# A change to a kernel

A Trainium2 kernel in raw Bass. Each change is traced through the code before it is run; then its result is given, and at the end why.

## The inputs

From the reference program:

~~~python
kernel_name = 'mk_early_fusion_embed_d2_tok_img768_r4_225593'
~~~

The reference program's inputs, by name, type and shape:

~~~text
x: float32 [32, 3, 64, 64]
x_txt: int32 [32, 32]
L0_tok_gamma: float32 [3840]
L0_tok_beta: float32 [3840]
L0_tok_W1: float32 [3840, 384]
L0_tok_b1: float32 [384]
L0_tok_W2: float32 [384, 192]
L0_tok_b2: float32 [192]
L0_txt_basin_coords: float32 [32000, 64]
L0_txt_proj_w: float32 [192, 64]
L0_txt_norm_w: float32 [192]
L0_attn_qkv_w: float32 [576, 192]
L0_attn_qkv_b: float32 [576]
L0_attn_proj_w: float32 [192, 192]
L0_attn_proj_b: float32 [192]
L0_attn_scale: float32 []
L0_attn_riem_scale: float32 []
L0_attn_grass_scale: float32 []
L0_attn_conv_w: float32 [12, 36]
L0_attn_conv_b: float32 [12]
L0_attn_bn_gamma: float32 [12]
L0_attn_bn_beta: float32 [12]
L0_attn_bn_mean: float32 [12]
L0_attn_bn_var: float32 [12]
L0_ffn_f_know: float32 [128, 192, 128]
L0_ffn_r_know: float32 [128, 128, 192]
L0_ffn_W_fk: float32 [192, 64]
L0_ffn_b_fk: float32 [64]
L0_ffn_W_rk: float32 [192, 64]
L0_ffn_b_rk: float32 [64]
L0_ffn_emb_fk: float32 [128, 64]
L0_ffn_emb_rk: float32 [128, 64]
L1_attn_proj_w: float32 [192, 192]
L1_attn_proj_b: float32 [192]
L1_ffn_phi: float32 [192, 64, 1]
L1_ffn_scale: float32 [1]
L1_ffn_w1: float32 [64, 192, 768]
L1_ffn_b1: float32 [64, 768]
L1_ffn_w2: float32 [64, 768, 192]
L1_ffn_b2: float32 [64, 192]
~~~

## The kernel

This version passes the check below. Parts that the changes do not touch are left out, as marked.

~~~python
from contextlib import ExitStack
import numpy as np
import concourse.bass as bass
from concourse import mybir
F32 = mybir.dt.float32
I32 = mybir.dt.int32
U32 = mybir.dt.uint32
ALU = mybir.AluOpType
ACT = mybir.ActivationFunctionType
X = mybir.AxisListType.X
B = 32
SEQ = 48
# ... lines 13 to 15 left out
HALF = 96
# ... lines 17 to 27 left out
RCH = SEQ // 8
NEUR = 128
RANK = 128
# ... lines 31 to 51 left out
def embed(nc, t, h_tok, gathered):
    with ExitStack() as ctx:
        def sb(name, shape, dt=F32):
            return ctx.enter_context(nc.sbuf_tensor(name, shape, dt))
        def pb(name, shape, dt=F32):
            return ctx.enter_context(nc.psum_tensor(name, shape, dt))
# ... lines 58 to 76 left out
        ident = sb("ident", [128, 128])
# ... lines 78 to 91 left out
        psS = [pb(f"psS{i}", [128, 512]) for i in range(4)]
# ... lines 93 to 112 left out
        def _(sp):
# ... lines 114 to 128 left out
        def _(pool):
# ... lines 130 to 135 left out
            nc.gpsimd.memset(ident[:], 0.0).then_inc(consts, 1)
# ... lines 137 to 141 left out
            nc.gpsimd.affine_select(out=ident[:], in_=ident[:], compare_op=ALU.not_equal, fill=1.0, base=0,
# ... lines 143 to 148 left out
        def _(act):
# ... lines 150 to 159 left out
            for stat in range(2):
                act.wait_ge(sums_out, stat + 1)
                for side_ in range(2):
                    for n in range(2):
                        src = psS[2 * side_ + n][:].rearrange("p (y x b) -> p y x b", y=4, x=4)
# ... lines 165 to 177 left out
        def _(pe):
# ... lines 179 to 194 left out
            def sums(stat):
# ... lines 196 to 198 left out
                for side_ in range(2):
                    for n in range(2):
                        last = nc.tensor.matmul(psS[2 * side_ + n][:], half1[:, side_, :],
                                                csum[:, stat, 16 * n:16 * n + 16, :], start=True, stop=True)
                last.then_inc(sums_out, 1)
            def rows_turned(g):
# ... lines 205 to 209 left out
                for i in range(4):
                    last = nc.tensor.transpose(psS[0][0:BASIN, 128 * i:128 * i + 128], rows[:, 4 * g + i, :], ident[:])
                last.then_inc(txT, 1)
            def texts(g):
                pe.wait_ge(s_in, 6 * 16)
                for i in range(4):
# ... lines 216 to 220 left out
                    nc.tensor.matmul(psS[1 + n % 3][:, 0:D], rowsT[:, g, 128 * i:128 * i + 128], projT[:],
# ... lines 222 to 249 left out
            for gh in range(4):
                for m in range(3):
                    last = nc.tensor.matmul(psS[gh][:, 0:D], hid[:, m, 128 * gh:128 * gh + 128], w2[:, m, :],
# ... lines 253 to 255 left out
        def _(v):
# ... lines 257 to 296 left out
            for g in range(2):
                v.wait_ge(txT, g + 1)
                nc.vector.tensor_copy(rowsT[:, g, :], psS[0][0:BASIN, :]).then_inc(txT_sb, 1)
                for i in range(4):
                    n = 4 * g + i
                    v.wait_ge(tx_ps, n + 1)
                    nc.vector.tensor_copy(txt[:, n, :], psS[1 + n % 3][:, 0:D]).then_inc(tx_free, 1)
# ... lines 304 to 354 left out
            for gh in range(4):
                v.wait_ge(img_ps, gh + 1)
                nc.vector.tensor_tensor(img[:, gh, :], psS[gh][:, 0:D], b2[:], ALU.add).then_inc(img_sb, 1)
        scope.close()
        phase.clear()
class Phase:
# ... lines 361 to 365 left out
    def clear(self):
        with self.nc.Block() as block:
            @block.sync
            def _(sp):
# ... lines 370 to 382 left out
def prepare(nc, t, keep, h_tok, m_dram):
    with ExitStack() as ctx:
        def sb(name, shape, dt=F32):
            return ctx.enter_context(nc.sbuf_tensor(name, shape, dt))
        phase = Phase(nc, ctx)
        sem = phase.sem
        h, xT, qkT, fac, ident = keep["h"], keep["xT"], keep["qkT"], keep["fac"], keep["ident"]
# ... lines 390 to 429 left out
        def _(pool):
# ... lines 431 to 440 left out
        def _(sp):
            sp.dma_start(h[:], h_tok.rearrange("(r b) s d -> (b s) r d", b=2)).then_inc(h_in, 16)
            for dst, src in ((wg, "wqk_groups"), (bg, "bqk_groups"), (ident, "ident")):
# ... lines 444 to 450 left out
        def _(pe):
            pe.wait_ge(w_in, 3 * 16)
            for g in range(8):
# ... lines 454 to 457 left out
                for j in range(4):
                    last = nc.tensor.transpose(ps[g % 4][0:HALF, HALF * j:HALF * j + HALF],
                                               xn[:, 4 * r + j, HALF * half:HALF * half + HALF], ident[0:HALF, 0:HALF])
# ... lines 461 to 504 left out
        def _(act):
# ... lines 506 to 565 left out
        def _(v):
# ... lines 567 to 578 left out
                    nc.vector.tensor_tensor(
                        fac[:].rearrange("p m n -> p n m")[:, bass.ds((i * 2 + u) * ROWS, ROWS), :],
                        ps[6 + u][:, 0:ROWS * HALF].rearrange("p (n m) -> p n m", n=ROWS),
                        bg[:].unsqueeze(1).to_broadcast([128, ROWS, HALF]), ALU.add).then_inc(f_sb, 1)
            v.wait_ge(f_sb, STEPS)
            ch = Steps(v, house)
            op = nc.vector
            ch.then(op.memset(Xk[:], 0.0))
            for j in range(HD):
                L, C = SEQ - j, HD - 1 - j
                u = A[:, :, j, j:SEQ]
                sq = tmp[:, 0:NM * L].rearrange("p (m l) -> p m l", m=NM)
                if 0 < j <= SHARED:
                    v.wait_ge(reflected, j)
                ch.then(op.tensor_tensor(sq, u, u, ALU.mult))
                op.tensor_reduce(n2[:], sq, X, ALU.add).then_inc(sq_sum, 1)
                ch.then(op.tensor_scalar(sg[:], A[:, :, j, j], 0.0, 2.0, ALU.is_ge, ALU.mult))
                v.wait_ge(norm_out, j + 1)
                nb = sg
                ch.then(op.scalar_tensor_tensor(out=nb[:], in0=sg[:], scalar=-1.0, in1=nrm[:], op0=ALU.add,
                                                op1=ALU.mult))
                op.tensor_tensor(A[:, :, j, j], A[:, :, j, j], nb[:], ALU.add).then_inc(columns, 1)
                v.wait_ge(columns, j + 1)
                ch.mark(op.tensor_scalar(rinv[:, :, j], nb[:], -1.0, None, ALU.mult))
                if C == 0:
                    ch.wait()
                    continue
                ch.mark(op.tensor_tensor(w2[:], nb[:], A[:, :, j, j], ALU.mult))
                own = VM if j < SHARED else NM
                prod, rest, us, ws = reflection(j, 0, own)
                ch.then(op.tensor_tensor(prod, rest, us, ALU.mult))
                ch.mark(op.tensor_reduce(w[:, 0:own, 0:C], prod, X, ALU.add))
                if j < SHARED:
                    v.wait_ge(prods, j + 1)
                    ch.mark(op.tensor_reduce(w[:, VM:NM, 0:C], reflection(j, VM, NM)[0], X, ALU.add))
                ch.then(op.reciprocal(w2[:], w2[:]))
                op.tensor_tensor(w[:, :, 0:C], w[:, :, 0:C], spread(w2[:], C), ALU.mult).then_inc(coeffs, 1)
                v.wait_ge(coeffs, j + 1)
                ch.then(op.tensor_tensor(prod, us, ws, ALU.mult))
                ch.then(op.tensor_tensor(rest, rest, prod, ALU.subtract))
            ch.then(op.reciprocal(rinv[:], rinv[:]))
            for j in range(HD - 1, -1, -1):
                C = HD - 1 - j
                ch.mark(op.tensor_copy(Xk[:, :, j, j], rinv[:, GH:NM, j]))
                if C == 0:
                    ch.wait()
                    continue
                prod = tmp[:, 0:GH * C * C].rearrange("p (m c i) -> p m c i", m=GH, c=C)
                row = A[:, GH:NM, j + 1:HD, j].unsqueeze(2).to_broadcast([128, GH, C, C])
                ch.then(op.tensor_tensor(prod, Xk[:, :, j + 1:HD, j + 1:HD], row, ALU.mult))
                ch.then(op.tensor_reduce(w[:, 0:GH, 0:C], prod, X, ALU.add, negate=True))
                ch.then(op.tensor_tensor(Xk[:, :, j + 1:HD, j], w[:, 0:GH, 0:C], spread(rinv[:, GH:NM, j], C), ALU.mult))
            for j in range(HD - 1, -1, -1):
                C = HD - 1 - j
                rhs = Xk[:, :, j, :]
                if C:
                    prod = tmp[:, 0:GH * HD * C].rearrange("p (m c i) -> p m c i", m=GH, c=HD)
                    row = A[:, 0:GH, j + 1:HD, j].unsqueeze(2).to_broadcast([128, GH, HD, C])
                    ch.then(op.tensor_tensor(prod, Y[:, :, :, j + 1:HD], row, ALU.mult))
                    ch.then(op.tensor_reduce(w[:, 0:GH, :], prod, X, ALU.add))
                    ch.then(op.tensor_tensor(w[:, 0:GH, :], rhs, w[:, 0:GH, :], ALU.subtract))
                    rhs = w[:, 0:GH, :]
                ch.then(op.tensor_tensor(Y[:, :, :, j], rhs, spread(rinv[:, 0:GH, j], HD), ALU.mult))
            op.tensor_copy(M[:].rearrange("p m a c -> p m c a"), Y[:]).then_inc(m_ready, 1)
            v.wait_ge(n_sb, 6)
            v.wait_ge(c_in, 5 * 16)
            own = rowmask[:].unsqueeze(1).to_broadcast([128, TOK // 8, 8])
            by8 = qn4[:].rearrange("p (c r) -> p c r", r=8)
            ch.then(op.tensor_tensor(by8, by8, own, ALU.mult))
            ch.then(op.tensor_reduce(qn4c[:], by8, X, ALU.add))
        scope.close()
        phase.clear()
def attend(nc, t, keep, m_dram, *to_clear):
    with ExitStack() as ctx:
        def sb(name, shape, dt=F32):
            return ctx.enter_context(nc.sbuf_tensor(name, shape, dt))
        phase = Phase(nc, ctx)
        sem = phase.sem
        qkT, v_all, kn4, qn4c, Mbd, ident, oT = (keep[n] for n in ("qkT", "v_all", "kn4", "qn4c", "Mbd", "ident", "oT"))
        mask6, bv, parity = sb("mask6", [HALF, HEADS_2]), sb("bv", [HALF, 2]), sb("parity", [SEQ, 2, D])
# ... lines 659 to 665 stand in the diff
        QX, GX = sb("QX", [HALF, 2, PAIR, HEADS_2]), sb("GX", [HALF, 2, PAIR, HEADS_2])
        S = [sb(f"S{k}", [128, 2, RCH * SEQ]) for k in range(3)]
        aq, sq, wq = (sb(n, [128, 2, RCH * SEQ]) for n in ("aq", "sq4", "wq"))
        P = sb("P", [HALF, 2, RCH, SEQ])
        mx, rs = sb("mx", [HALF, 2, RCH]), sb("rs", [HALF, 2, 2, RCH])
        pT, vst = sb("pT", [SEQ, 2, SEQ * HEADS]), sb("vst", [SEQ, 2, 2, D])
        psS = ctx.enter_context(nc.psum_tensor("psSc", [128, 2, 2, 512], F32))
        psY = ctx.enter_context(nc.psum_tensor("psY", [128, 2, 512], F32))
        psX = ctx.enter_context(nc.psum_tensor("psX", [128, 2, 512], F32))
        W = RCH * SEQ
        Yv, Tv = psY[0:HALF, :, 0:W], psX[0:SEQ, :, 0:W]
        psA = psY[0:HALF, 1, 0:D].rearrange("p (h n) -> p h n", h=2)
        psO = psX[0:HALF, :, W:W + PAIR]
        names = ("c_in4 m_in zeros cleared dve4 dve4b sk_ps gaps inv_in inv_std mix_set m_st a_ps qx kst gx s_ps s_sq s_g s_k a_sb w_sb s_r y_ps "
                 "z_sb e_sb p_sb t_ps t_sb v_st o_ps o_sb").split()
        q = {n: sem("at_" + n) for n in names}
        scope = ctx.enter_context(ExitStack())
        block = scope.enter_context(nc.Block())
        def has_before(p):
            return not isinstance(p, int) or p > 0
        def pair(a, p, axis_len=PAIR):
            return a[:, :, bass.ds(p * axis_len, axis_len)]
        @block.sync
        def _(sp):
            for dst, src in ((mask6, "mask6"), (mix, "mix"), (bncol, "bncol"), (bv, "bv"), (parity, "parity")):
                sp.dma_start(dst[:], t[src]).then_inc(q["c_in4"], 16)
            for dst, src in ((mixr, "bnrow"), (scl, "scales")):
                sp.dma_start(dst[:], t[src].partition_broadcast(128)).then_inc(q["c_in4"], 16)
            for half in range(2):
                for h in range(HEADS_2):
                    g, m = divmod(HEADS_2 * half + h, GH)
                    sp.dma_start(Mbd[HD * h:HD * h + HD, half, :, HD * h:HD * h + HD],
                                 m_dram[B * g:B * g + B, m].rearrange("b a c -> a b c")).then_inc(q["m_in"], 16)
            sp.wait_ge(q["zeros"], 1)
            for dram in to_clear:
                rows = dram.rearrange("(p r) d -> p (r d)", p=128)
                for n in range(0, rows.shape[1], CLEAR):
                    sp.dma_start(rows[:, n:n + CLEAR], zeros[:]).then_inc(q["cleared"], 16)
            sp.wait_ge(q["cleared"], 16 * sum(dram.shape[0] * dram.shape[1] // (128 * CLEAR) for dram in to_clear))
        @block.gpsimd
        def _(pool):
            def rows_by_head(p):
                if has_before(p):
                    pool.wait_ge(q["sk_ps"], p)
                nc.gpsimd.tensor_tensor(QX[:], spread(pair(qkT[:, 0:2], p), HEADS_2),
                                        mask6[:].unsqueeze(1).unsqueeze(1).to_broadcast([HALF, 2, PAIR, HEADS_2]),
                                        ALU.mult).then_inc(q["qx"], 1)
            def matrices(p):
                if has_before(p):
                    pool.wait_ge(q["a_ps"], p)
                nc.gpsimd.tensor_copy(Mst[:], Mbd[:, :, bass.ds(p * 2, 2), :]).then_inc(q["m_st"], 1)
            def keys_and_norms(p):
                if has_before(p):
                    pool.wait_ge(q["s_ps"], p)
                nc.gpsimd.tensor_copy(kst[:], pair(qkT[:, 2:4], p)).then_inc(q["kst"], 1)
                if has_before(p):
                    pool.wait_ge(q["w_sb"], p)
                nc.gpsimd.tensor_tensor(
                    aq[:].rearrange("p b (c m) -> p b c m", c=RCH),
                    kn4[:, bass.ds(p * PAIR, PAIR)].rearrange("p (b m) -> p b m", b=2).unsqueeze(2).to_broadcast([128, 2, RCH, SEQ]),
                    spread(qn4c[:, bass.ds(p * 2 * RCH, 2 * RCH)].rearrange("p (b c) -> p b c", b=2), SEQ),
                    ALU.add).then_inc(q["a_sb"], 1)
            def values_staged(p):
                if has_before(p):
                    pool.wait_ge(q["o_ps"], p)
                nc.gpsimd.tensor_tensor(vst[:], v_all[:, bass.ds(p * 2, 2), :].unsqueeze(1).to_broadcast([SEQ, 2, 2, D]),
                                        parity[:].unsqueeze(2).to_broadcast([SEQ, 2, 2, D]), ALU.mult).then_inc(q["v_st"], 1)
            def turn(i, last=False):
                keys_and_norms(i + 1)
                values_staged(i)
                if not last:
                    matrices(i + 2)
                    rows_by_head(i + 2)
            nc.gpsimd.memset(zeros[:], 0.0).then_inc(q["zeros"], 1)
            pool.wait_ge(q["c_in4"], 7 * 16)
            pool.wait_ge(q["m_in"], 12 * 16)
            matrices(0)
            rows_by_head(0)
            keys_and_norms(0)
            matrices(1)
            rows_by_head(1)
            turn(0)
            with pool.Fori(0, PAIRS - 3) as i:
                turn(i + 1)
            turn(PAIRS - 2, last=True)
            values_staged(PAIRS - 1)
        @block.tensor
        def _(pe):
            def keys(p):
                pe.wait_ge(q["m_st"], p + 1)
                for half in range(2):
                    for bb in range(2):
                        last = nc.tensor.matmul(psA[:, half, SEQ * bb:SEQ * bb + SEQ], Mst[:, half, bb, :],
                                                qkT[:, half, bass.ds((p * 2 + bb) * SEQ, SEQ)], start=True, stop=True)
                last.then_inc(q["a_ps"], 1)
            def scores(p, kind, bb):
                rows = (QX, GX)[kind]
                if kind == 0 and bb == 0:
                    if has_before(p):
                        pe.wait_ge(q["s_k"], p)
                    pe.wait_ge(q["qx"], p + 1)
                    pe.wait_ge(q["kst"], p + 1)
                if kind == 1 and bb == 0:
                    pe.wait_ge(q["gx"], p + 1)
                for c in range(RCH):
                    for half in range(2):
                        last = nc.tensor.matmul(
                            psS[64 * half:64 * half + SEQ, kind, bb, SEQ * c:SEQ * c + SEQ],
                            rows[:, half, SEQ * bb + 8 * c:SEQ * bb + 8 * c + 8, :].rearrange("p n h -> p (n h)"),
                            kst[:, half, SEQ * bb:SEQ * bb + SEQ], start=True, stop=True)
                if bb:
                    last.then_inc(q["s_ps"] if kind else q["sk_ps"], 1)
            def mixed(p, last_pair=False):
                pe.wait_ge(q["s_g"], p + 1)
                pe.wait_ge(q["s_k"], p + 1)
                if not last_pair:
                    pe.wait_ge(q["gx"], p + 2)
                for k in (0, 2, 1):
                    if k == 1:
                        pe.wait_ge(q["s_r"], p + 1)
                    for bb in range(2):
                        last = nc.tensor.matmul(Yv[:, bb, :], mix[:, k, :], S[k][:, bb, :], start=(k == 0), stop=(k == 1))
                last.then_inc(q["y_ps"], 1)
            def weights_turned(p, bb):
                if bb == 0:
                    if has_before(p):
                        pe.wait_ge(q["o_sb"], p)
                    pe.wait_ge(q["p_sb"], p + 1)
                else:
                    pe.wait_ge(q["t_sb"], p * 2 + 1)
                nc.tensor.transpose(psX[0:HALF, 0, 0:HALF], P[:, bb, 0:2, :].rearrange("p c m -> p (c m)"),
                                    ident[0:HALF, 0:HALF])
                for c in range(1, RCH):
                    last = nc.tensor.transpose(Tv[:, c // 3, HALF * (c % 3):HALF * (c % 3) + HALF], P[:, bb, c, :],
                                               ident[0:HALF, 0:HALF])
                last.then_inc(q["t_ps"], 1)
            def values(p, bb):
                if bb == 0:
                    pe.wait_ge(q["v_st"], p + 1)
                    pe.wait_ge(q["t_sb"], p * 2 + 2)
                    nc.tensor.matmul(psX[0:HALF, 0, W + D:W + D + 1], pT[:, 0, 0:HALF], vst[:, 0, 0, 0:1],
                                     start=True, stop=True)
                for half in range(2):
                    for odd in range(2):
                        for two in range(HEADS_2 // 2):
                            o = HEADS_2 * half + 2 * two + odd
                            last = nc.tensor.matmul(psO[32 * two:32 * two + 32, half, SEQ * bb:SEQ * bb + SEQ],
                                                    vst[:, odd, bb, HALF * half + 32 * two:HALF * half + 32 * two + 32],
                                                    pT[:, bb, o:SEQ * HEADS:HEADS], start=(odd == 0), stop=(odd == 1))
                if bb:
                    last.then_inc(q["o_ps"], 1)
            def turn(i):
                weights_turned(i - 1, 0)
                keys(i + 1)
                weights_turned(i - 1, 1)
                mixed(i)
                values(i - 1, 0)
                values(i - 1, 1)
                scores(i + 1, 0, 0)
# ... lines 825 to 830 stand in the diff
            for kind in range(2):
                for bb in range(2):
                    scores(0, kind, bb)
            keys(1)
            scores(1, 0, 0)
            mixed(0)
            scores(1, 0, 1)
            scores(1, 1, 0)
            scores(1, 1, 1)
            turn(1)
            with pe.Fori(0, PAIRS - 3) as i:
                turn(i + 2)
            for bb in range(2):
                weights_turned(PAIRS - 2, bb)
            mixed(PAIRS - 1, last_pair=True)
            for bb in range(2):
                values(PAIRS - 2, bb)
            for bb in range(2):
                weights_turned(PAIRS - 1, bb)
            for bb in range(2):
                values(PAIRS - 1, bb)
        @block.scalar
        def _(act):
            def first_scores(p):
                act.wait_ge(q["sk_ps"], p + 1)
                nc.scalar.activation(sq[:], psS[:, 0, :, 0:W], ACT.Square, scale=float(np.sqrt(2.0))).then_inc(q["s_sq"], 1)
                nc.scalar.activation(S[0][:], psS[:, 0, :, 0:W], ACT.Copy).then_inc(q["s_k"], 1)
            def grass_scores(p):
                act.wait_ge(q["s_ps"], p + 1)
                nc.scalar.activation(S[2][:], psS[:, 1, :, 0:W], ACT.Square).then_inc(q["s_g"], 1)
            def roots(p):
                act.wait_ge(q["w_sb"], p + 1)
                nc.scalar.activation(S[1][:], wq[:], ACT.Sqrt).then_inc(q["s_r"], 1)
            def exponents(p):
                act.wait_ge(q["z_sb"], p + 1)
                nc.scalar.activation(P[:], P[:], ACT.Exp).then_inc(q["e_sb"], 1)
            def weights_out(p, bb):
                act.wait_ge(q["t_ps"], p * 2 + (bb + 1))
                nc.scalar.activation(pT[:, bb, :].rearrange("p (a n) -> p a n", a=2), Tv, ACT.Copy).then_inc(q["t_sb"], 1)
            def turn(i):
                weights_out(i - 1, 0)
                roots(i)
                weights_out(i - 1, 1)
                finish(i)
            def finish(i):
                exponents(i)
                first_scores(i + 1)
                grass_scores(i + 1)
            act.wait_ge(q["inv_in"], 1)
            act.wait_ge(q["c_in4"], 7 * 16)
            nc.scalar.activation(mixr[:, 1, :], mixr[:, 1, :], ACT.Sqrt, bias=eps[:, 0:1])
            nc.scalar.activation(inv[:, 0:1], bncol[:, 4:5], ACT.Sqrt, bias=eps[0:HALF, 0:1]).then_inc(q["inv_std"], 1)
            first_scores(0)
            grass_scores(0)
            roots(0)
            finish(0)
            with act.Fori(0, PAIRS - 2) as i:
                turn(i + 1)
            weights_out(PAIRS - 2, 0)
            roots(PAIRS - 1)
            weights_out(PAIRS - 2, 1)
            exponents(PAIRS - 1)
            for bb in range(2):
                weights_out(PAIRS - 1, bb)
        @block.vector
        def _(v):
            op = nc.vector
            def grass_rows(p):
                v.wait_ge(q["a_ps"], p + 1)
                op.tensor_tensor(GX[:], spread(psA, HEADS_2),
                                 mask6[:].unsqueeze(1).unsqueeze(1).to_broadcast([HALF, 2, PAIR, HEADS_2]),
                                 ALU.mult).then_inc(q["gx"], 1)
            def riemannian(p, ch):
                v.wait_ge(q["s_sq"], p + 1)
                v.wait_ge(q["a_sb"], p + 1)
                ch.then(op.tensor_tensor(wq[:], aq[:], sq[:], ALU.subtract))
                op.tensor_scalar(wq[:], wq[:], 0.0, 1e-8, ALU.max, ALU.add).then_inc(q["w_sb"], 1)
            def less_max(p, ch):
                v.wait_ge(q["y_ps"], p + 1)
                Y = Yv.rearrange("p b (c m) -> p b c m", c=RCH)
# ... lines 911 to 922 left out
            def outputs(p):
# ... lines 924 to 927 left out
                last.then_inc(q["o_sb"], 1)
            def turn(i, ch):
# ... lines 930 to 935 left out
                assert ch.n == PER
            op.memset(psS[:], 0.0).then_inc(q["gaps"], 1)
# ... lines 938 to 957 left out
            turn(1, Steps(v, q["dve4b"], base=1 + PER))
            with v.Fori(0, PAIRS - 3) as i:
                turn(i + 2, Steps(v, q["dve4b"], base=1 + 2 * PER, turn=i, per=PER))
            ch = Steps(v, q["dve4b"], base=1 + PER * (PAIRS - 1))
# ... lines 962 to 971 left out
def route(nc, t, keep, xn_dram, h_dram, x_slots, scat):
    with ExitStack() as ctx:
        def sb(name, shape, dt=F32):
            return ctx.enter_context(nc.sbuf_tensor(name, shape, dt))
        h, xT, oT, ident = keep["h"], keep["xT"], keep["oT"], keep["ident"]
# ... lines 977 to 1003 left out
        def _(sp):
# ... lines 1005 to 1017 left out
        def _(pe):
# ... lines 1019 to 1030 left out
            nc.tensor.transpose(ps[4][:, 0:128], emb2[:].rearrange("p f d -> p (f d)"), ident[:]).then_inc(q["e_ps"], 1)
            for g in range(8):
# ... lines 1033 to 1038 left out
                for j in range(4):
                    last = nc.tensor.transpose(ps[g % 4][0:HALF, HALF * j:HALF * j + HALF],
                                               sq[:, 4 * r + j, HALF * half:HALF * half + HALF], ident[0:HALF, 0:HALF])
# ... lines 1042 to 1077 left out
            nc.tensor.matmul(ps[6][:, 0:2], ident[:], nbf[:], start=False, stop=True).then_inc(q["en_ps"], 1)
# ... lines 1079 to 1084 left out
        def _(act):
# ... lines 1086 to 1112 left out
        def _(pool):
# ... lines 1114 to 1122 left out
        def _(v):
# ... lines 1124 to 1209 left out
def routed_bank(nc, phase, ctx, keep, psT, psO, banks_free, bank, scat, gath, w_in, w_out, slots_in, slots_out, weights,
# ... lines 1211 to 1219 left out
    def sb(name, shape, dt=F32):
        return ctx.enter_context(nc.sbuf_tensor(f"{name}_b{bank}", shape, dt))
    pos, w4, eid, ident = (keep[n] for n in ("pos", "w4", "eid", "ident"))
# ... lines 1223 to 1232 left out
    def sem(n):
        return phase.sem(f"rd{bank}_{n}")
# ... lines 1235 to 1285 left out
    def tensor(pe):
        def turned(i, p):
            if p % PPG == 0:
                pe.wait_ge(x_ld[p // PPG], i * 16 + 16)
            for j in range(2):
                for c in range(PARTS):
                    last = nc.tensor.transpose(psT[p][0:HW, TILE * (PARTS * j + c):TILE * (PARTS * j + c + 1)],
                                               xb[p // PPG][:, 2 * (p % PPG) + j, HW * c:HW * c + HW], ident[:])
# ... lines 1294 to 1320 left out
        if tail:
            pe.wait_ge(y_sb, TURNS * PPT)
            for g in range(GATHERS):
                pe.wait_ge(unit, g + 1)
                for half in range(2):
                    for i in range(TPG):
                        last = nc.tensor.transpose((psT, psO)[half][g][0:HALF, TILE * i:TILE * i + TILE],
                                                   xnt[:, TPG * g + i, HALF * half:HALF * half + HALF], ident[:])
# ... lines 1329 to 1417 left out
def routed(nc, t, keep, scat, gath, x_slots, f_slots, g_slots, r_slots, h_in, h_out, xn_out, hf, h3):
    with ExitStack() as ctx:
        psT, psO = ([ctx.enter_context(nc.psum_tensor(f"{n}{p}", [128, 512], F32)) for p in range(4)]
# ... lines 1421 to 1424 left out
        restore, _ = routed_bank(nc, phase, ctx, keep, psT, psO, read, 1, scat[1], gath[1], RANK, D, g_slots, r_slots,
# ... lines 1426 to 1429 left out
        def _(pool):
# ... lines 1431 to 1433 left out
        def _(sp):
# ... lines 1435 to 1437 left out
        def _(pe):
# ... lines 1439 to 1441 left out
        def _(act):
# ... lines 1443 to 1445 left out
        def _(v):
# ... lines 1447 to 1450 left out
def slots(nc, t, keep, h_dram, xn_dram, y_dram, out):
    with ExitStack() as ctx:
        def sb(name, shape, dt=F32):
            return ctx.enter_context(nc.sbuf_tensor(name + "_s", shape, dt))
        h, xT, ident = keep["h"], keep["xT"], keep["ident"]
# ... lines 1456 to 1485 left out
        def _(sp):
# ... lines 1487 to 1530 left out
        def _(pool):
# ... lines 1532 to 1541 left out
        def _(pe):
# ... lines 1543 to 1561 left out
            for g in range(2):
                for j in range(8):
                    r = 8 * g + j
                    last = nc.tensor.transpose(ps[2 + g][0:HALF, SLOTS * j:SLOTS * j + SLOTS],
                                               dT[:, 2 * r:2 * r + 2, :].rearrange("p b m -> p (b m)"), ident[0:SLOTS, 0:SLOTS])
# ... lines 1567 to 1587 left out
            def turned(j):
                pe.wait_ge(q["h_sb"], j + 1)
                for c in range(HCH):
                    last = nc.tensor.transpose(ps[2 + c // 3][:, 128 * (c % 3):128 * (c % 3) + 128],
                                               hrow[:, c // 3, 128 * (c % 3):128 * (c % 3) + 128], ident[:])
# ... lines 1593 to 1615 left out
            for g in range(4):
                for j in range(4):
                    last = nc.tensor.transpose(ps[4 + g][:, PAIR * j:PAIR * j + PAIR],
                                               Cp[:, 4 * g + j].rearrange("p b n -> p (b n)"), ident[0:HALF, 0:HALF])
# ... lines 1620 to 1632 left out
        def _(act):
# ... lines 1634 to 1661 left out
        def _(v):
# ... lines 1663 to 1737 left out
def build(nc, t):
# ... lines 1739 to 1745 left out
    with ExitStack() as ctx:
        gathered = [ctx.enter_context(nc.semaphore(f"gathered{g}")) for g in range(2)]
        scat = [ctx.enter_context(nc.semaphore(f"scattered{bank}")) for bank in range(2)]
        gath = [[ctx.enter_context(nc.semaphore(f"routed_in{bank}_{g}")) for g in range(4)] for bank in range(2)]
        embed(nc, t, h_tok, gathered)
        def hold(scope, *tensors):
            for name, shape, dt in tensors:
                keep[name] = scope.enter_context(nc.sbuf_tensor("keep_" + name, shape, dt))
        keep = {}
        hold(ctx, ("h", [HALF, PAIRS, D], F32), ("ident", [128, 128], F32), ("xT", [HALF, 2, TOK], F32))
# ... lines 1756 to 1771 left out
def lay_out(a):
# ... lines 1773 to 1799 left out
    out |= {
        "ident": np.eye(128, dtype=np.float32),
# ... lines 1802 to 1855 left out
~~~

## The check

Each version is built for the chip and then run in the instruction-level simulator with its race detector on. The run must end, and the outputs must be finite and agree with the reference within bounds. A version can fail by a data race, a semaphore race, a deadlock, NaN or inf, wrong values, a read of memory that it has not written, or a refusal by the build. The simulator fills memory that was never written with NaN and refuses most reads of bytes that still belong to an earlier tile.

## Change 1, to the kernel above

~~~diff
--- before.py
+++ after.py
@@ -659,7 +659,7 @@
         mix, mixr, scl, bncol = sb("mix", [128, 3, HALF]), sb("mixr", [128, 2, HALF]), sb("scl", [128, 3]), sb("bncol", [HALF, 5])
         inv, bias, eps = sb("inv", [HALF, 2]), sb("bias", [HALF, 1]), sb("eps4", [128, 2])
         CLEAR = BLOCKS * SLOT // 128 * 16
-        PER = 5
+        PER, UNREAD = 5, 13
         zeros = sb("zeros", [128, CLEAR])
         kst = sb("kst", [HALF, 2, PAIR])
         Mst = sb("Mst", [HALF, 2, 2, HALF])
@@ -825,6 +825,10 @@
                 scores(i + 1, 0, 1)
                 scores(i + 1, 1, 0)
                 scores(i + 1, 1, 1)
+                unread()
+            def unread():
+                for _ in range(UNREAD):
+                    nc.tensor.matmul(psS[0:HALF, 0, 0, W:W + HALF], kst[:, 0, :], kst[:, 0, :], start=True, stop=True)
             pe.wait_ge(q["gaps"], 1)
             pe.wait_ge(q["mix_set"], 1)
             keys(0)
~~~

### Trace

1. Hunk one turns `PER = 5` into `PER, UNREAD = 5, 13`; `PER` keeps its value. Hunk two adds `unread()` at the end of the tensor engine's `turn(i)` and defines it: 13 matmuls reading `kst[:, 0, :]` as both operands and writing `psS[0:HALF, 0, 0, W:W + HALF]`, with no wait and no increment.

2. Do the names resolve? `unread` is defined after the body of `turn` but before the first call `turn(1)`. `W = RCH * SEQ` = 6 * 48 = 288, set in the same outer function. Python finds both.

3. Is the operand legal? `kst` is `[HALF, 2, PAIR]` with PAIR 96 (two batches of 48), so each operand is 96 partitions by 96 columns in SBUF, and the output is 96 by 96 fp32. Columns 288 to 383 end at byte 1536 of a 2048-byte bank, so one bank holds it. `start=True, stop=True` on each opens no accumulation group. Nothing for the build to refuse here.

4. Could the junk spoil scores? `scores` writes columns 0 to 287 of that bank, and the readers take `psS[:, 0, :, 0:W]`, again 0 to 287. Values in 288 to 383 are read by no printed line. Clearing the written bits of the bank harms nothing, since every `scores` matmul also uses `start=True`. By value the output stays right.

5. Who else touches `kst`? `keys_and_norms(p)` on gpsimd: `pool.wait_ge(q["s_ps"], p)` and then `tensor_copy(kst[:], pair(qkT[:, 2:4], p))`. The wait stands for the last reader of the earlier pair, because `s_ps` is incremented by the last matmul of `scores(p - 1, 1, 1)`.

6. Counts of `s_ps`: `scores(0, 1, 1)` makes it 1, `scores(1, 1, 1)` makes it 2, and `turn(1)` runs `scores(2, 1, 1)`, making it 3. Only then does `unread()` issue 13 matmuls reading `kst`. Gpsimd's `turn(2)` begins with `keys_and_norms(3)`, whose wait `s_ps >= 3` is already met. Its write to both halves of `kst` can begin while the 13 matmuls read half 0.

7. Does another gpsimd wait in front hold that copy back? Before it, `turn(1)` does `values_staged(1)` (`o_ps >= 1`), `matrices(3)` (`a_ps >= 3`, which `keys(2)` gives in tensor `turn(1)`; `keys(0)` and `keys(1)` gave 1 and 2) and `rows_by_head(3)` (`sk_ps >= 3`, from `scores(2, 0, 1)`). All those increments are issued ahead of `unread()`. None of them covers its reads.

8. Middle and last trips: tensor `turn(7)` raises `s_ps` to 9 and gpsimd's `keys_and_norms(9)` waits for exactly 9. With PAIRS = 16, tensor `turn(14)` raises it to 16, and the last copy, `keys_and_norms(15)`, waits for 15 from `turn(13)`. So turns 1 to 13 each have an unordered read against the following write; turn 14 has no later copy.

9. The bank: does ScalarE read `(kind 0, bb 0)` meanwhile? `first_scores(2)` waits `sk_ps >= 3`, met at the end of `scores(2, 0, 1)`, and runs two activations over `psS[:, 0, :, 0:W]`, the second raising `s_k` to 3. After that increment the tensor queue runs `scores(2, 1, 0)` and `scores(2, 1, 1)` (in kind 1 banks) and then `unread()`. Its next wait on `s_k` to 3 is in `scores(3, 0, 0)` or `mixed(2)`, in the next turn.

10. So the 13 writes into quadrants 0 to 2 of that bank are not ordered with the ScalarE reads. The Trainium skill's PSUM page says a TensorE write and a ScalarE read in one bank and quadrant collide even at disjoint columns. The columns differ, yet the bank is shared: a second fault.

11. Do semaphore values or progress change? `unread()` adds no increment and no wait, so every count above stands and no cycle appears. Initialisation is fine also: `kst` has been written before the first read, under `pe.wait_ge(q["kst"], p + 1)`.

12. Ranking: the missing order between `unread()` and the `kst` copy holds on every schedule from `turn(1)` on, and the bank conflict stands in the same turn. Both are of one kind, unordered accesses, and both come ahead of any wrong value. The forecast is that the race detector stops this version on a data race.

Verdict before the run: it fails with a data race (chance of passing: 3 in 100).

### Result

The version failed with a data race.

~~~text
PsumBankConflict: PSUM bank conflict (core 0): PE WRITE(psSc) and the earlier Activation READ(psSc) both use PSUM bank 0, partitions 0-31, and nothing orders them: the earlier instruction is Activation instruction #128 and engine PE is only synchronized with Activation instructions through #125.
Prior Instruction I-2635 : ACT Activation out=[dt.float32@S0_set:[[576, 128], [1, 576]]] in=[dt.float32@psSc_set:[[2048, 128], [512, 2], [1, 288]], 0, 1, 0] func=ActivationFunctionType.Copy  update:S[at_s_k]++1
Current Instruction I-2313 :  PE Matmult out=[dt.float32@psSc_set+288:[[2048, 96], [1, 96]]] in=[dt.float32@kst_set:[[192, 96], [1, 96]], dt.float32@kst_set:[[192, 96], [1, 96]]] start_tensor_calc=True stop_tensor_calc=True tile_size=(128, 128) tile_position=(0, 0) 
~~~

## Trying a fix

Step 10 found this: I-2313, a matmul of `unread()`, writes bank 0 while I-2635, the `at_s_k` Copy (Activation #128), is unordered; PE is synchronized only through #125. The repair must keep the junk inside kind 1, before `s_ps`; that also cures step 6's `kst` race.

~~~diff
--- before.py
+++ after.py
@@ -825,9 +825,9 @@
                 scores(i + 1, 0, 1)
                 scores(i + 1, 1, 0)
+                unread()
                 scores(i + 1, 1, 1)
-                unread()
             def unread():
                 for _ in range(UNREAD):
-                    nc.tensor.matmul(psS[0:HALF, 0, 0, W:W + HALF], kst[:, 0, :], kst[:, 0, :], start=True, stop=True)
+                    nc.tensor.matmul(psS[0:HALF, 1, 0, W:W + HALF], kst[:, 0, :], kst[:, 0, :], start=True, stop=True)
             pe.wait_ge(q["gaps"], 1)
             pe.wait_ge(q["mix_set"], 1)
~~~

`mixed(i)` has waited `s_g >= i + 1`, so ScalarE's earlier kind 1 reads are over. The next ones wait for `s_ps`, now raised after the junk; the `kst` copy waits for the same increment. No count changes. The junk's `start=True` clears written bits over finished scores, but not their data, and nothing accumulates there. The remaining risk is small: a left-out line that touches the bank. Chance of passing: 93 in 100.

The patched version passed the check.

The run confirms that the two edits together remove the reported conflict; neither was tested alone, and the patched version was not run on a chip. The patch cures the fault and keeps all 13 matmuls, but `grass_scores` and the `kst` copy now wait behind them. "must keep the junk inside kind 1" is too strong: kind 0, just before `scores(i + 1, 0, 1)`, is ordered too.

## Why change 1 failed

The deciding rule is in the message and on the Trainium skill's PSUM page: ordering goes by bank and quadrant, so disjoint columns do not help. By that page a chip that overlaps the two raises `PSUM_COLLISION`, and the reads mostly return wrong data; that was not run. Before the change, `pe.wait_ge(q["s_k"], p)` in `scores` protected that bank.

The trace in hindsight. The forecast was right. Step 10 decided it: it names the reported pair, and the bank is settled by the message.

Step 9 has one false phrase: "After that increment the tensor queue runs `scores(2, 1, 0)`", said just after `s_k` reaches 3. No printed tensor wait in `turn(1)` asks for `s_k` 3; only `sk_ps` reaching 3 comes before. Its later line that the next `s_k` wait is in the next turn is true.

Step 12 ranks the `kst` race first; the simulator reported the bank conflict instead. The `kst` race follows from the printed waits (`s_ps` >= 3 is met before `unread()`), but the message does not name it.

To carry over. When matmuls are added that write a PSUM bank, even only its spare columns, find the waits that order them against every ScalarE or VectorE access of that bank and quadrant, reads and writes alike: after the earlier accesses, and before the later ones. Check also which semaphore already frees their SBUF operands for rewriting.
